# Reworked hand-over from the projection phase to the attention loop: first score row, first value chunk, exponential order and prologue loads

A Trainium2 kernel in raw Bass, reviewed for correctness before it was run.

## The reference

~~~python
import numpy as np
import jax
import jax.numpy as jnp
def _softmax(x, axis=-1):
    return jax.nn.softmax(x, axis=axis)
def _gelu(x):
    return jax.nn.gelu(x, approximate=True)
def _silu(x):
    return jax.nn.silu(x)
def _sigmoid(x):
    return jax.nn.sigmoid(x)
def _layernorm(x, axis=-1, eps=1e-5):
    m = jnp.mean(x, axis=axis, keepdims=True)
    v = jnp.var(x, axis=axis, keepdims=True)
    return (x - m) / jnp.sqrt(v + eps)
def _scatter_add(tgt, idx, src, axis=0):
    return tgt.at[idx].add(src)
def _segment_sum(src, seg, n):
    return jax.ops.segment_sum(src, seg, n)
kernel_name = 'mk_adj_resnorm_d1_adj_1024_4cbaf3'
def setup_inputs(seed: int = 0):
    np.random.seed(seed)
    _w = jnp.asarray
    def _rec_inputs():
        import jax
        import jax.numpy as jnp
        _gk = jax.random.key(seed)
        x = -0.0002928 + 1 * jax.random.normal(jax.random.fold_in(_gk, 1), (4096, 1024), jnp.float32)
        _w = (1.0 + jnp.arange(4096, dtype=jnp.float32)) ** -0.5
        _w = _w / _w.mean()
        _pij = jnp.clip(0.0078125 * _w[:, None] * _w[None, :], 0.0, 1.0)
        _a = jax.random.uniform(jax.random.fold_in(_gk, 2), (4096, 4096)) < _pij
        _af = _a.astype(jnp.float32)
        adj = _af
        return x, adj
    x, adj = _rec_inputs()
    def _L0_gnn_setup():
        import jax, jax.numpy as jnp
        import numpy as np
        N = 4096
        D_IN = 1024
        H = 16
        DH = D_IN // H
        ALPHA = 0.2
        MASK_VAL = -65500.0
        key = jax.random.key(seed)
        ks = jax.random.split(key, 7)
        x = jax.random.normal(ks[0], (N, D_IN), dtype=jnp.float32)
        adj = jax.random.randint(ks[1], (N, N), 0, 2).astype(jnp.float32)
        s = 1.0 / np.sqrt(D_IN)
        W_seq = jax.random.normal(ks[2], (D_IN, D_IN), dtype=jnp.float32) * s
        a1 = jax.random.normal(ks[3], (DH,), dtype=jnp.float32) / np.sqrt(DH)
        a2 = jax.random.normal(ks[4], (DH,), dtype=jnp.float32) / np.sqrt(DH)
        W_out = jax.random.normal(ks[5], (D_IN, D_IN), dtype=jnp.float32) * s
        b_out = jax.random.normal(ks[6], (D_IN,), dtype=jnp.float32) * 0.01
        return {'x': x, 'adj': adj, 'W_seq': W_seq, 'a1': a1, 'a2': a2, 'W_out': W_out, 'b_out': b_out}
    _L0_gnn_all = _L0_gnn_setup()
    _L0_gnn_in = {k: v for k, v in _L0_gnn_all.items() if k in ('W_seq', 'a1', 'a2', 'W_out', 'b_out', )}
    del _L0_gnn_all
    return {
        "x": x,
        "adj": adj,
        "L0_gnn_W_seq": _L0_gnn_in["W_seq"],
        "L0_gnn_a1": _L0_gnn_in["a1"],
        "L0_gnn_a2": _L0_gnn_in["a2"],
        "L0_gnn_W_out": _L0_gnn_in["W_out"],
        "L0_gnn_b_out": _L0_gnn_in["b_out"],
    }
def reference(x, adj, L0_gnn_W_seq, L0_gnn_a1, L0_gnn_a2, L0_gnn_W_out, L0_gnn_b_out):
    import jax
    import jax.numpy as jnp
    def _L0_gnn_ref(x, adj, W_seq, a1, a2, W_out, b_out):
        import jax, jax.numpy as jnp
        import numpy as np
        N = 4096
        D_IN = 1024
        H = 16
        DH = D_IN // H
        ALPHA = 0.2
        MASK_VAL = -65500.0
        seq = (x @ W_seq).reshape(N, H, DH)
        score1 = jnp.einsum('nhd,d->hn', seq, a1)
        score2 = jnp.einsum('nhd,d->hn', seq, a2)
        scores = score1[:, :, None] + score2[:, None, :]
        scores = jax.nn.leaky_relu(scores, negative_slope=ALPHA)
        scores = scores + (1.0 - adj)[None, :, :] * MASK_VAL
        attn = jax.nn.softmax(scores, axis=-1)
        hidden = jnp.einsum('hij,jhd->ihd', attn, seq).reshape(N, D_IN)
        hidden = hidden @ W_out + b_out
        return jax.nn.elu(hidden)
    x = _layernorm(x + _L0_gnn_ref(x, adj, L0_gnn_W_seq, L0_gnn_a1, L0_gnn_a2, L0_gnn_W_out, L0_gnn_b_out), axis=-1)
    return x
_drawn_inputs = setup_inputs
def setup_inputs(seed=0):
    import zlib
    import numpy as np
    out = dict(_drawn_inputs(seed))
    spreads = {}
    factors = {'L0_gnn_b_out': 6.155}
    for name, (base, spread) in spreads.items():
        noise = np.random.default_rng([zlib.crc32(name.encode()), seed]).standard_normal(out[name].shape)
        drawn = base * np.exp(spread * noise) if base else spread * noise
        out[name] = jnp.asarray(drawn.astype(out[name].dtype))
    for name, factor in factors.items():
        out[name] = (out[name] * factor).astype(out[name].dtype)
    return out
~~~

## The kernel before

This version passed the check below.

Parts that the change does not touch are left out, as marked.

~~~python
import math
from contextlib import ExitStack
import concourse.bass as bass
from concourse import mybir
F32 = mybir.dt.float32
F16 = mybir.dt.float16
BF16 = mybir.dt.bfloat16
F8 = mybir.dt.float8e4
U8 = mybir.dt.uint8
I8 = mybir.dt.int8
U16 = mybir.dt.uint16
ALU = mybir.AluOpType
ACT = mybir.ActivationFunctionType
AX = mybir.AxisListType
P = 128
N, D, H = 4096, 1024, 16
DH = D // H
NT = N // P
KT = D // P
HALF = D // 2
HH = H // 2
BLK = 8
BN = BLK * P
NB = N // BN
G = H * NB
NQ = NT // 2
V1 = DH + 1
V2 = 2 * V1
CT = NT // NB
EPS = 1e-5
W_SCALE = 256.0
H_SCALE = 16.0
V_SCALE = 2.0 ** 15
MASK_ONE = 64.0
CMP_SLOTS = 4
SLOTS = 4
SLOT = [q % SLOTS for q in range(NQ)]
LAST_USE = [max(p - NQ for p in range(NQ + q) if SLOT[p % NQ] == SLOT[q]) for q in range(NQ)]
RS = 9
DMA = 16
def build(nc, x, adj, w_seq, a1, a2, w_out, b_out, out):
    seq_d = nc.dram_tensor("seq_d", (N, D), F32).ap()
    hid_d = nc.dram_tensor("hid_d", (2, N, D), F16).ap()
    wo_d = nc.dram_tensor("wo_d", (2, KT, P, D), F16).ap()
    col_d = nc.dram_tensor("col_d", (P, 2, H, NT), F32).ap()
    s1_d = nc.dram_tensor("s1_d", (H * NT, P), F32).ap()
# ... lines 47 to 55 left out
    with ctx:
        def sb(name, shape, dt, c=None):
            return (c or ctx).enter_context(nc.sbuf_tensor(name, shape, dt))
        def sem(name):
            return ctx.enter_context(nc.semaphore(name))
# ... lines 61 to 94 left out
        vcol = sb("vcol", [P, 2, CT], F32, ph3)
        den = sb("den", [P, 2, BLK], F32, ph3)
        amax = sb("amax", [P, H], F32, ph3)
        ginv = sb("ginv", [P, H], F32, ph3)
        ph3.close()
        tmpa = rhs[:, 0, 0:4 * H * NT // V2 // 2 + 2, :, :].rearrange("p a b c -> p (a b c)")[
            :, 0:4 * H * NT].bitcast(F32).rearrange("p (r h t) -> p r h t", r=2, t=NT)
        colB = rhs[:, 1, 0:4 * H * NT // V2 // 2 + 2, :, :].rearrange("p a b c -> p (a b c)")[
            :, 0:4 * H * NT].bitcast(F32).rearrange("p (r h t) -> p r h t", r=2, t=NT)
        hid_part = [mix.rearrange("p t c -> p (t c)").bitcast(F16).rearrange("p (t c) -> p t c", t=BLK)[
            :, :, V2 + i * DH:V2 + (i + 1) * DH] for i in range(2)]
        w_raw = adjT[:, NT - KT:NT, :].bitcast(F32)
        wo_raw = adjT[:, 0:4, 3 * N // 4:N].bitcast(F32)
        wo_part = [adjT[:, 4 + 2 * i:6 + 2 * i, 3 * N // 4:N].bitcast(F16) for i in range(2)]
        s1T = cmp[:, :, :, :].rearrange("p a b c -> p (a b c)")[:, 0:4 * 4 * P].bitcast(F32)\
            .rearrange("p (k c) -> p k c", k=4)
        ph13.close()
        ph4 = ExitStack()
        o_w = sb("o_w", [P, 2, KT, D], F16, ph4)
# ... lines 114 to 126 left out
        ph4.close()
        ps = ctx.enter_context(nc.psum_tensor("ps", [P, 8, HALF], F32))
        xT_ps = ps[:, 0:2, :].rearrange("p a c -> p (a c)")
        adjT_ps = [ps[:, 2 + b, :].bitcast(BF16).rearrange("p (g c) -> p g c", c=P) for b in range(2)]
        proj_ps = [ps[:, 4 + b, :] for b in range(4)]
        names = """ident_made a_loaded w_hi_made w_split
            degree_made lonely_made adj_fixed xT_written xhi_made xlo_made adjT_written adjT_act
            adjT_dve proj_written seq_copied seq_reduced prod_made score_made
            stat_made stat_reduced ginv_made expin_made exp_made s1T_written s1T_copied
            s1_stored col_stored cmp_act cmp_dve pos_made neg_made pos_used neg_used rhs_step
            bank_ready bank_free mixA_made parts_added hidden_step den_made den_step hout_made hid_stored stage_loaded
            wo_read wo_step wo_stored wo_loaded b_loaded
            half_made  o_written
            z_made e_in_made e_made y_made y2_made bn_made mv_made rstd_made nmr_made yn_made
            """.split()
        s = type("Sems", (), {n: sem(n) for n in names})
        x_loaded, adj_loaded, seq_stored, s1row_loaded, hT_loaded, \
            xres_loaded, o_stored = ([sem(f"{n}_{u}") for u in range(2)] for n in (
                "x_loaded", "adj_loaded", "seq_stored", "s1row_loaded", "hT_loaded", "xres_loaded", "o_stored"))
        w_loaded = [sem(f"w_loaded_{k}") for k in range(KT)]
        tally = {e: sem(e + "_tally") for e in ("sp", "pool", "act", "dve", "pe")}
        def wait_alone(eng, name, semaphore, value):
            eng.wait_ge(semaphore, value)
            eng.sem_inc(tally[name], 1)
        def row_loads(g, slot):
            return (g - slot) * (DMA // 2) + DMA
        block = ctx.enter_context(nc.Block())
        @block.sync
        def _(sp):
            sp.dma_start(a_row[:, 0, :], a1.partition_broadcast(P)).then_inc(s.a_loaded, DMA)
            sp.dma_start(a_row[:, 1, :], a2.partition_broadcast(P)).then_inc(s.a_loaded, DMA)
            for k in range(KT):
                sp.dma_start(w_raw[:, k, :], w_seq[k * P:(k + 1) * P, :]).then_inc(w_loaded[k], DMA)
                if k < 2:
                    sp.dma_start(xin[:, k, :], x_t[k, :, :]).then_inc(x_loaded[k], DMA)
            def load_x(r0, r1):
                with sp.Fori(r0, r1) as r:
                    for u in range(2):
                        sp.wait_ge(s.xT_written, 2 * r + u - 1)
                        sp.dma_start(xin[:, u, :], x_t[2 * r + u, :, :]).then_inc(x_loaded[u], DMA)
            load_x(1, 3 * NT // 8)
            sp.wait_ge(s.wo_stored, 2 * KT * DMA)
            load_x(3 * NT // 8, NT // 2)
            sp.wait_ge(s.s1T_copied, 1)
            sp.dma_start(s1_d.rearrange("(k r) c -> r k c", r=P), s1T).then_inc(s.s1_stored, DMA)
            for n in range(2):
                sp.wait_ge(seq_stored[n], (NT + 1) * DMA)
            sp.wait_ge(s.exp_made, 3)
            sp.dma_start(col_d, colB).then_inc(s.col_stored, DMA)
            def load_stage(head, part):
                sp.dma_start(stage[:, :, :], seq_ld[head, part, :, :, :]).then_inc(s.stage_loaded, DMA)
                sp.dma_start(col[:, :, :], col_d[:, :, head, bass.ds(part * CT, CT)]).then_inc(s.stage_loaded, DMA)
            sp.wait_ge(s.s1T_written, 1)
            sp.wait_ge(s.col_stored, DMA)
            load_stage(0, 0)
            sp.wait_ge(s.s1_stored, DMA)
            def load_row(g, slot):
                sp.dma_start(s1row[:, slot, :], s1_g[g, :].partition_broadcast(P)).then_inc(s1row_loaded[slot], DMA)
            load_row(0, 0)
            load_row(1, 1)
            for c in range(1, NB + 1):
                sp.wait_ge(s.rhs_step, RS * c)
                load_stage(c // NB, c % NB)
            def store_hidden(head, part, g):
                sp.wait_ge(s.hout_made, g + 1)
                for i in range(2):
                    sp.dma_start(hid_st[i, head, part, :, :, :], hid_part[i]).then_inc(s.hid_stored, DMA)
            def next_row(g, slot):
                wait_alone(sp, "sp", s.cmp_act, (g + 1) * (NT * 3 // 4))
                wait_alone(sp, "sp", s.cmp_dve, (g + 1) * (NT // 4))
                load_row(g + 2, slot)
            with sp.Fori(0, H - 2) as hd:
                for b in range(NB):
                    g, c = hd * NB + b, b + 5
                    store_hidden(hd, b, g)
                    next_row(g, b % 2)
                    sp.wait_ge(s.rhs_step, RS * (g + 5))
                    load_stage(hd + c // NB, c % NB)
            for g in range(G - 2 * NB, G - 1):
# ... lines 206 to 208 left out
                if g + 5 < G:
                    sp.wait_ge(s.rhs_step, RS * (g + 5))
                    load_stage((g + 5) // NB, (g + 5) % NB)
            sp.wait_ge(s.neg_made, NQ * G)
            sp.dma_start(o_w[:, :, :, :], wo_d.rearrange("i k p c -> p i k c")).then_inc(s.wo_loaded, DMA)
            sp.dma_start(b_row[:, :], b_out.partition_broadcast(P)).then_inc(s.b_loaded, DMA)
            def load_out(t, u):
                for i, dst in enumerate((hT_hi, hT_lo)):
# ... lines 217 to 231 left out
        def _(pool):
            for i, m in enumerate((ident_b, ident_f)):
                nc.gpsimd.memset(m[:, :], 0.0).then_inc(s.ident_made, 1)
                pool.wait_ge(s.ident_made, 2 * i + 1)
                nc.gpsimd.affine_select(out=m[:, :], in_=m[:, :], compare_op=ALU.not_equal, fill=1.0,
# ... lines 237 to 245 left out
            for k in range(KT):
# ... lines 247 to 249 left out
                pool.wait_ge(s.wo_read, (k + 1) * DMA)
                nc.gpsimd.tensor_scalar(wo_raw, wo_raw, W_SCALE, None, ALU.mult).then_inc(s.wo_step, 1)
                pool.wait_ge(s.wo_step, 3 * k + 1)
                if k:
                    pool.wait_ge(s.wo_stored, 2 * k * DMA)
                hi, lo = (w.rearrange("p i (a c) -> p i a c", a=2) for w in wo_part)
                whole = wo_raw.rearrange("p (i a) c -> p i a c", a=2)
                nc.gpsimd.tensor_copy(hi, whole).then_inc(s.wo_step, 1)
                pool.wait_ge(s.wo_step, 3 * k + 2)
                nc.gpsimd.tensor_tensor(lo, whole, hi, ALU.subtract).then_inc(s.wo_step, 1)
                pool.wait_ge(s.wo_step, 3 * k + 3)
                for i, part in enumerate(wo_part):
                    pool.dma_start(wo_d[i, k, :, :].rearrange("p (a c) -> p a c", a=2), part)\
                        .then_inc(s.wo_stored, DMA)
            load_adj(KT + 1, NT // 2)
            pool.wait_ge(s.stat_made, 2)
            nc.gpsimd.partition_all_reduce(stat_r[:, :, :], stat[:, :, :], P, bass.bass_isa.ReduceOp.max)\
                .then_inc(s.stat_reduced, 1)
            pool.wait_ge(s.exp_made, 3)
            pool.wait_ge(s.ginv_made, 2)
            def chunk(c, head, part, par):
                pool.wait_ge(s.stage_loaded, (c + 1) * 2 * DMA)
                if not isinstance(c, int):
                    wait_alone(pool, "pool", s.bank_ready, BLK * NB * (head - 1))
                ts = bass.ds(part * CT, CT)
                nc.gpsimd.tensor_tensor(vcol[:, :, :], col[:, :, :],
                                        ginv[:, bass.ds(head, 1)].unsqueeze(2).to_broadcast([P, 2, CT]),
                                        ALU.mult).then_inc(s.rhs_step, 1)
                pool.wait_ge(s.rhs_step, RS * c + 1)
                for br in range(2):
                    n = RS * c + 1 + 4 * br
                    nc.gpsimd.tensor_tensor(vbuf[:, :, 0:DH], stage[:, :, :],
                                            vcol[:, br, :].unsqueeze(2).to_broadcast([P, CT, DH]),
                                            ALU.mult).then_inc(s.rhs_step, 1)
                    nc.gpsimd.tensor_copy(vbuf[:, :, DH], col[:, br, :]).then_inc(s.rhs_step, 1)
                    pool.wait_ge(s.rhs_step, n + 2)
                    nc.gpsimd.tensor_copy(rhs[:, par, ts, br, 0:V1], vbuf[:, :, :]).then_inc(s.rhs_step, 1)
                    wait_alone(pool, "pool", s.rhs_step, n + 3)
                    nc.gpsimd.tensor_tensor(rhs[:, par, ts, br, V1:V2], vbuf[:, :, :],
                                            rhs[:, par, ts, br, 0:V1], ALU.subtract)\
                        .then_inc(s.rhs_step, 1)
                    pool.wait_ge(s.rhs_step, n + 4)
            for c in range(NB):
                chunk(c, 0, c, 0)
            def combine(g):
                pool.wait_ge(s.bank_free, BLK * (g + 2))
                both = mix[:, :, 0:DH]
                nc.gpsimd.tensor_tensor(both, both, mix[:, :, V1:V1 + DH], ALU.add)\
                    .then_inc(s.parts_added, 1)
                pool.wait_ge(s.parts_added, g + 1)
                wait_alone(pool, "pool", s.den_made, g + 1)
                nc.gpsimd.tensor_tensor(both, both,
                                        den[:, 1, :].unsqueeze(2).to_broadcast([P, BLK, DH]), ALU.mult)\
                    .then_inc(s.hidden_step, 1)
                wait_alone(pool, "pool", s.hidden_step, 2 * g + 1)
                nc.gpsimd.tensor_copy(hid_part[0], both).then_inc(s.hidden_step, 1)
                wait_alone(pool, "pool", s.hidden_step, 2 * g + 2)
                nc.gpsimd.tensor_tensor(hid_part[1], both, hid_part[0], ALU.subtract)\
                    .then_inc(s.hout_made, 1)
            for b in range(NB):
                chunk(b + NB, 1, b, 1)
                combine(b)
            with pool.Fori(1, H - 1) as hd:
                par = (hd + 1) % 2
                for b in range(NB):
                    chunk((hd + 1) * NB + b, hd + 1, b, par)
                    combine(hd * NB + b)
            for b in range(NB):
                combine((H - 1) * NB + b)
            pool.wait_ge(s.hid_stored, 2 * G * DMA)
            nc.gpsimd.memset(minus_half[:, :], -0.5).then_inc(s.half_made, 1)
            pool.wait_ge(s.half_made, 1)
            with pool.Fori(0, NT // 2) as r:
# ... lines 323 to 328 left out
        def _(act):
            for k in range(KT):
                act.wait_ge(w_loaded[k], DMA)
                nc.scalar.activation(w_hi[:, k, :], w_raw[:, k, :], ACT.Copy, scale=W_SCALE)\
                    .then_inc(s.w_hi_made, 1)
            def degrees(t, r, u):
                act.wait_ge(adj_loaded[u], (r + 1) * DMA)
                nc.scalar.activation(adj_in[:, u, :], adj_in[:, u, :], ACT.Copy,
                                     accum_out=degree[:, u:u + 1]).then_inc(s.degree_made, 1)
            def x_high(t, u):
                act.wait_ge(s.xT_written, t + 1)
                nc.scalar.activation(xT_hi[:, u, :], xT_ps, ACT.Copy).then_inc(s.xhi_made, 1)
            def adj_copy(t, g):
                act.wait_ge(s.adjT_written, 4 * t + g + 1)
                nc.scalar.activation(adjT[:, 8 * g:8 * g + 8, bass.ds(t * P, P)], adjT_ps[0],
                                     ACT.Copy).then_inc(s.adjT_act, 1)
            def seq_copy(t, u, n):
                act.wait_ge(s.proj_written, 2 * t + n + 1)
                act.wait_ge(s.seq_reduced, 2 * t + n + 1)
                act.wait_ge(seq_stored[n], (t + 1) * DMA)
                nc.scalar.activation(seq_o[:, n * HALF:(n + 1) * HALF], proj_ps[2 * u + n],
                                     ACT.Copy, scale=1.0 / W_SCALE).then_inc(s.seq_copied, 1)
                act.wait_ge(s.seq_copied, 2 * t + n + 1)
                act.dma_start(seq_st[t, :, n * HALF:(n + 1) * HALF],
                              seq_o[:, n * HALF:(n + 1) * HALF]).then_inc(seq_stored[n], DMA)
            def project_tile(t, r, u, more):
                adj_copy(t, 0)
# ... lines 356 to 364 left out
                for u in range(2):
                    project_tile(2 * r + u, r, u, True)
            for u in range(2):
                project_tile(NT - 2 + u, NT // 2 - 1, u, u == 0)
            act.wait_ge(s.s1T_written, 1)
            for n in range(2):
                act.wait_ge(seq_stored[n], (NT + 1) * DMA)
            nc.scalar.activation(s1T, ps[:, 0, :].rearrange("p (k c) -> p k c", k=4), ACT.Copy)\
                .then_inc(s.s1T_copied, 1)
            act.wait_ge(s.expin_made, 2)
            nc.scalar.activation(rowA[:, :, :], rowA[:, :, :], ACT.Exp).then_inc(s.exp_made, 1)
            nc.scalar.activation(rowC[:, :, :], rowC[:, :, :], ACT.Exp).then_inc(s.exp_made, 1)
            act.wait_ge(s.expin_made, 4)
            nc.scalar.activation(colB[:, :, :, :], colB[:, :, :, :], ACT.Exp).then_inc(s.exp_made, 1)
            act.wait_ge(s.s1_stored, DMA)
            def compare(slot_row, head, j, slot, jj):
                nc.scalar.activation(cmp[:, slot, jj, :].bitcast(I8), s1row[:, slot_row, :], ACT.Sign,
                                     scale=-1.0, bias=ns2[:, head, j:j + 1]).then_inc(s.cmp_act, 1)
            def pairs(g, head, slot_row, qs):
                for q in qs:
                    if q == 0:
                        act.wait_ge(s1row_loaded[slot_row], row_loads(g, slot_row))
                    if not (isinstance(g, int) and g == 0 and q < CMP_SLOTS):
                        wait_alone(act, "act", s.pos_made, NQ * g + q - CMP_SLOTS + 1)
                    compare(slot_row, head, 2 * q, q % CMP_SLOTS, 0)
                    if q % 2 == 0:
                        compare(slot_row, head, 2 * q + 1, q % CMP_SLOTS, 1)
            def evacuate(g, head, part):
                if not isinstance(g, int) or g > 0:
                    act.wait_ge(s.hid_stored, 2 * g * DMA)
                for k in range(BLK):
                    act.wait_ge(s.bank_ready, BLK * g + k + 1)
                    nc.scalar.activation(mix[:, k, :], ps[:, k, 0:V2], ACT.Copy,
                                         scale=rowA[:, head, bass.ds(part * BLK + k, 1)])\
                        .then_inc(s.mixA_made, 1)
            act.wait_ge(s.exp_made, 3)
            act.wait_ge(s.ginv_made, 1)
            early, late = range(CMP_SLOTS), range(CMP_SLOTS, NQ)
            pairs(0, 0, 0, range(NQ))
            pairs(1, 0, 1, early)
            evacuate(0, 0, 0)
            with act.Fori(0, H - 1) as hd:
                for b in range(1, NB + 1):
                    g, n = hd * NB + b, b + 1
                    head, part = hd + b // NB, b % NB
                    pairs(g, head, b % 2, late)
                    pairs(g + 1, hd + n // NB, n % 2, early)
                    evacuate(g, head, part)
            for g in range(G - NB + 1, G):
# ... lines 414 to 417 left out
            def output_tile(t, u):
                act.wait_ge(s.e_in_made, t + 1)
                nc.scalar.activation(ebuf[:, u, :], ebuf[:, u, :], ACT.Exp).then_inc(s.e_made, 1)
                act.wait_ge(s.nmr_made, t + 1)
                nc.scalar.activation(ybuf[:, u, :], ybuf[:, u, :], ACT.Identity,
                                     scale=rstd[:, u:u + 1], bias=nmr[:, u, 0:1]).then_inc(s.yn_made, 1)
                act.wait_ge(s.yn_made, t + 1)
                act.dma_start(out_t[t, :, :], ybuf[:, u, :]).then_inc(o_stored[u], DMA)
            with act.Fori(0, NT // 2) as r:
                for u in range(2):
                    output_tile(2 * r + u, u)
        @block.vector
        def _(dve):
# ... lines 431 to 454 left out
            def scores(t, n):
# ... lines 456 to 459 left out
                for v, dst in ((0, s1), (1, s2)):
                    i = 4 * t + 2 * n + v
                    nc.vector.tensor_tensor(pr, half, a_row[:, v, :].unsqueeze(1)
                                            .to_broadcast([P, HH, DH]), ALU.mult).then_inc(s.prod_made, 1)
                    dve.wait_ge(s.prod_made, i + 1)
                    nc.vector.tensor_reduce(dst[:, hs, bass.ds(t, 1)].rearrange("p h o -> p (h o)"),
                                            pr, AX.X, ALU.add).then_inc(s.score_made, 1)
                    dve.wait_ge(s.score_made, i + 1)
                nc.vector.tensor_reduce(smax[:, hs, bass.ds(t, 1)].rearrange("p h o -> p (h o)"),
# ... lines 469 to 482 left out
                    project_tile(2 * r + u, u, True)
            for u in range(2):
                project_tile(NT - 2 + u, u, u == 0)
            dve.wait_ge(s.seq_reduced, 2 * NT + 2)
            dve.wait_ge(s.score_made, 4 * NT)
            nc.vector.tensor_reduce(stat[:, 0, :], s2[:, :, :], AX.X, ALU.max).then_inc(s.stat_made, 1)
            nc.vector.tensor_reduce(stat[:, 1, :], smax[:, :, :], AX.X, ALU.max).then_inc(s.stat_made, 1)
            dve.wait_ge(s.stat_reduced, 1)
            dve.wait_ge(s.s1T_written, 1)
            for n in range(2):
                dve.wait_ge(seq_stored[n], (NT + 1) * DMA)
            top = stat_r[:, 0, :].unsqueeze(2).to_broadcast([P, H, NT])
            nc.vector.tensor_scalar(amax[:, :], stat_r[:, 1, :], 1e-30, None, ALU.max).then_inc(s.den_step, 1)
            nc.vector.tensor_tensor(tmpa[:, 0, :, :], s1[:, :, :], top, ALU.add).then_inc(s.den_step, 1)
            nc.vector.tensor_tensor(tmpa[:, 1, :, :], s2[:, :, :], top, ALU.subtract).then_inc(s.den_step, 1)
            dve.wait_ge(s.den_step, 3)
            nc.vector.tensor_scalar(rowA[:, :, :], tmpa[:, 0, :, :], 0.8, 0.0, ALU.mult, ALU.min)\
                .then_inc(s.expin_made, 1)
            nc.vector.tensor_scalar(rowC[:, :, :], tmpa[:, 0, :, :], -0.8, 0.0, ALU.mult, ALU.min)\
                .then_inc(s.expin_made, 1)
            nc.vector.tensor_scalar(colB[:, 0, :, :], tmpa[:, 1, :, :], math.log(V_SCALE), None, ALU.add)\
                .then_inc(s.expin_made, 1)
            nc.vector.tensor_scalar(colB[:, 1, :, :], tmpa[:, 1, :, :], 0.2, math.log(V_SCALE),
                                    ALU.mult, ALU.add).then_inc(s.expin_made, 1)
            nc.vector.tensor_scalar(ns2[:, :, :], s2[:, :, :], -1.0, None, ALU.mult).then_inc(s.ginv_made, 1)
            nc.vector.reciprocal(ginv[:, :], amax[:, :]).then_inc(s.ginv_made, 1)
            dve.wait_ge(s.exp_made, 3)
            nc.vector.sem_inc(s.bank_free, BLK)
            def compare(pair):
                g, head, part, row, q = pair
                if q == 1:
                    dve.wait_ge(s1row_loaded[row], row_loads(g, row))
                if not (isinstance(g, int) and g == 0 and q < CMP_SLOTS):
                    dve.wait_ge(s.pos_made, NQ * g + q - CMP_SLOTS + 1)
                nc.vector.tensor_scalar(cmp[:, q % CMP_SLOTS, 1, :], s1row[:, row, :],
                                        ns2[:, head, 2 * q + 1:2 * q + 2], MASK_ONE,
                                        ALU.is_gt, ALU.mult).then_inc(s.cmp_dve, 1)
            def adj_pair(part, q):
                return adjT[:, 2 * q:2 * q + 2, bass.ds(part * BN, BN)].bitcast(U16)
            def make_pos(pair):
                g, head, part, row, q = pair
                if q % 2 == 1:
                    dve.wait_ge(s.cmp_dve, NQ // 2 * g + q // 2 + 1)
                dve.wait_ge(s.cmp_act, 3 * NQ // 2 * g + 3 * (q // 2) + 2 + q % 2)
                last = LAST_USE[q]
                start = isinstance(g, int) and g == 0
                if not (start and last < 0):
                    dve.wait_ge(s.neg_made, NQ * g + last + 1)
                if last == -1:
                    if not start:
                        dve.wait_ge(s.bank_ready, BLK * g)
                elif not (start and last < 0):
                    dve.wait_ge(s.pos_used, (NQ - 1) * g + last + 1 + (last < 0))
                nc.vector.tensor_tensor(pos[:, SLOT[q], :, :].bitcast(U16), adj_pair(part, q),
                                        cmp[:, q % CMP_SLOTS, :, :].bitcast(U16),
                                        ALU.bitwise_and).then_inc(s.pos_made, 1)
            def make_neg(pair):
                g, head, part, row, q = pair
                last = LAST_USE[q]
                if last != -1 and not (isinstance(g, int) and g == 0 and last < 0):
                    dve.wait_ge(s.neg_used, (NQ - 1) * g + last + 1 + (last < 0))
                dve.wait_ge(s.pos_made, NQ * g + q + 1)
                nc.vector.tensor_tensor(neg[:, SLOT[q], :, :].bitcast(U16), adj_pair(part, q),
                                        pos[:, SLOT[q], :, :].bitcast(U16),
                                        ALU.bitwise_xor).then_inc(s.neg_made, 1)
            def masks(pairs):
                for i, pair in enumerate(pairs):
                    make_pos(pair)
# ... lines 551 to 555 left out
            def evacuate(g, head, part):
                for k in range(BLK):
                    dve.wait_ge(s.mixA_made, BLK * g + k + 1)
                    nc.vector.scalar_tensor_tensor(out=mix[:, k, :], in0=ps[:, k, V2:2 * V2],
                                                   scalar=rowC[:, head, bass.ds(part * BLK + k, 1)],
                                                   in1=mix[:, k, :], op0=ALU.mult, op1=ALU.add)\
                        .then_inc(s.bank_free, 1)
                dve.wait_ge(s.bank_free, BLK * (g + 2))
                if not (isinstance(g, int) and g == 0):
                    dve.wait_ge(s.hout_made, g)
                nc.vector.tensor_tensor(den[:, 0, :], mix[:, :, DH], mix[:, :, V1 + DH], ALU.add)\
                    .then_inc(s.den_step, 1)
                dve.wait_ge(s.den_step, 2 * g + 4)
                nc.vector.reciprocal(den[:, 1, :], den[:, 0, :]).then_inc(s.den_step, 1)
                dve.wait_ge(s.den_step, 2 * g + 5)
                nc.vector.tensor_scalar(den[:, 1, :], den[:, 1, :], amax[:, bass.ds(head, 1)], H_SCALE,
                                        ALU.mult, ALU.mult)\
                    .then_inc(s.den_made, 1)
            masks([(0, 0, 0, 0, q) for q in range(NQ)] + [(1, 0, 1, 1, q) for q in (0, 1)])
            evacuate(0, 0, 0)
            with dve.Fori(0, H - 1) as hd:
                for b in range(1, NB + 1):
                    g, n = hd * NB + b, b + 1
                    head, part = hd + b // NB, b % NB
                    masks([(g, head, part, b % 2, q) for q in range(2, NQ)]
                          + [(g + 1, hd + n // NB, n % NB, n % 2, q) for q in (0, 1)])
                    evacuate(g, head, part)
            for g in range(G - NB + 1, G):
                masks([(g, H - 1, g % NB, g % 2, q) for q in range(2, NQ)]
# ... lines 585 to 589 left out
            def output_tile(t, r, u):
                for n in range(2):
                    cs = slice(n * HALF, (n + 1) * HALF)
                    dve.wait_ge(s.o_written, 2 * t + n + 1)
                    nc.vector.scalar_tensor_tensor(out=zbuf[:, u, cs], in0=proj_ps[2 * u + n],
                                                   scalar=1.0 / (W_SCALE * H_SCALE), in1=b_row[:, cs],
                                                   op0=ALU.mult, op1=ALU.add).then_inc(s.z_made, 1)
                dve.wait_ge(s.z_made, 2 * t + 2)
                nc.vector.tensor_scalar(ebuf[:, u, :], zbuf[:, u, :], 0.0, None, ALU.min)\
# ... lines 599 to 626 left out
        def _(pe):
# ... lines 628 to 642 left out
            def transpose_x(t, r, u):
                pe.wait_ge(x_loaded[u], (r + 1) * DMA)
                transpose_rows(xin[:, u, :], s.xT_written)
            def transpose_adj(t, u, g):
                for i in range(8):
                    j = 8 * g + i
                    last = nc.tensor.transpose(adjT_ps[g % 2][:, i, :],
                                               adj_in[:, u, j * P:(j + 1) * P], ident_b[:, :])
                last.then_inc(s.adjT_written, 1)
            def project_tile(t, r, u, more):
                pe.wait_ge(s.adj_fixed, t + 1)
                pe.wait_ge(s.xlo_made, t + 1)
                transpose_adj(t, u, 0)
                transpose_adj(t, u, 1)
                project(2 * u, xT_hi[:, u, :], xT_lo[:, u, :], w_hi, w_lo, 0).then_inc(s.proj_written, 1)
                pe.wait_ge(s.adjT_act, 2 * t + 1)
                transpose_adj(t, u, 2)
                pe.wait_ge(s.adjT_dve, 2 * t + 1)
                transpose_adj(t, u, 3)
                if more:
                    transpose_x(t + 1, r + u, 1 - u)
                project(2 * u + 1, xT_hi[:, u, :], xT_lo[:, u, :], w_hi, w_lo, 1).then_inc(s.proj_written, 1)
            transpose_x(0, 0, 0)
            pe.wait_ge(s.w_split, KT)
            with pe.Fori(0, NT // 2 - 1) as r:
                for u in range(2):
                    project_tile(2 * r + u, r, u, True)
            for u in range(2):
                project_tile(NT - 2 + u, NT // 2 - 1, u, u == 0)
            pe.wait_ge(s.seq_reduced, 2 * NT + 2)
            for k in range(4):
                last = nc.tensor.transpose(ps[:, 0, k * P:(k + 1) * P],
                                           s1[:, 4 * k:4 * k + 4, :].rearrange("p h t -> p (h t)"),
                                           ident_f[:, :])
            last.then_inc(s.s1T_written, 1)
            pe.wait_ge(s.s1T_copied, 1)
            pe.wait_ge(s.seq_copied, 2 * NT)
            def mm(k, m, sl, jj, par, j, br, start, stop):
                return nc.tensor.matmul(ps[:, k, br * V2:(br + 1) * V2],
                                        m[:, sl, jj, k * P:(k + 1) * P].bitcast(F8),
                                        rhs[:, par, j, br, :], start=start, stop=stop,
                                        skip_group_check=True)
            def chunk_made(hp, par, c):
                wait_alone(pe, "pe", s.rhs_step, RS * (NB * (2 * hp + par) + c + 1))
            with pe.Fori(0, H // 2) as hp:
                for par in range(2):
                    with pe.Fori(0, NB) as b:
                        g = (2 * hp + par) * NB + b
                        chunk_made(hp, par, 0)
                        wait_alone(pe, "pe", s.neg_made, NQ * g + 1)
                        for k in range(BLK):
                            wait_alone(pe, "pe", s.bank_free, BLK * g + k + 1)
                            for jj in range(2):
                                p_ = mm(k, pos, SLOT[0], jj, par, jj, 0, jj == 0, False)
                            if k == BLK - 1:
                                p_.then_inc(s.pos_used, 1)
                            for jj in range(2):
                                n_ = mm(k, neg, SLOT[0], jj, par, jj, 1, False, False)
                        n_.then_inc(s.neg_used, 1)
                        for q in range(1, NQ - 1):
                            sl = SLOT[q]
                            if q % (NQ // NB) == 0:
                                chunk_made(hp, par, q * NB // NQ)
                            wait_alone(pe, "pe", s.pos_made, NQ * g + q + 1)
                            for jj in range(2):
                                for k in range(BLK):
                                    last = mm(k, pos, sl, jj, par, 2 * q + jj, 0, False, False)
                            last.then_inc(s.pos_used, 1)
                            wait_alone(pe, "pe", s.neg_made, NQ * g + q + 1)
                            for jj in range(2):
                                for k in range(BLK):
                                    last = mm(k, neg, sl, jj, par, 2 * q + jj, 1, False, False)
                            last.then_inc(s.neg_used, 1)
                        q, sl = NQ - 1, SLOT[NQ - 1]
                        wait_alone(pe, "pe", s.neg_made, NQ * g + q + 1)
                        for k in range(BLK):
                            for jj in range(2):
                                mm(k, pos, sl, jj, par, 2 * q + jj, 0, False, False)
                            for jj in range(2):
                                last = mm(k, neg, sl, jj, par, 2 * q + jj, 1, False, jj == 1)
                            last.then_inc(s.bank_ready, 1)
            def output_tile(t, r, u):
                pe.wait_ge(hT_loaded[u], 2 * (r + 1) * DMA)
# ... lines 726 to 737 left out
_INS = ["x", "adj", "L0_gnn_W_seq", "L0_gnn_a1", "L0_gnn_a2", "L0_gnn_W_out", "L0_gnn_b_out"]
def kernel(**inputs):
# ... lines 740 to 744 left out
    for name in _INS:
        a = _np.ascontiguousarray(inputs[name])
        arrays[f"in_{name}"] = a
        args.append(nc.dram_tensor(f"in_{name}", a.shape, mybir.dt.from_np(a.dtype), kind="ExternalInput").ap())
    out = nc.dram_tensor("out", (N, D), F32, kind="ExternalOutput").ap()
# ... lines 750 to 753 left out
~~~

## The change

The change shortens the idle stretch between the projections and the first attention matmul. The first score row is built on chip by transposing a broadcast column of `s1` and copying it from PSUM, rather than going through DRAM. Head 0's `seq` values are loaded early into unused space of `rhs[:, 1]`. The first value chunk is made by VectorE and ScalarE while GpSimd makes chunks 1 to 3, and the column exponentials move ahead of the row ones.

~~~diff
--- before.py
+++ after.py
@@ -100,8 +100,13 @@
         tmpa = rhs[:, 0, 0:4 * H * NT // V2 // 2 + 2, :, :].rearrange("p a b c -> p (a b c)")[
             :, 0:4 * H * NT].bitcast(F32).rearrange("p (r h t) -> p r h t", r=2, t=NT)
         colB = rhs[:, 1, 0:4 * H * NT // V2 // 2 + 2, :, :].rearrange("p a b c -> p (a b c)")[
             :, 0:4 * H * NT].bitcast(F32).rearrange("p (r h t) -> p r h t", r=2, t=NT)
+        spare = rhs[:, 1, :, :, :].rearrange("p t b c -> p (t b c)").bitcast(F32)
+        s0, s1_, s2_ = 2 * H * NT, 2 * H * NT + NT * DH, 2 * H * NT + NT * DH + 2 * CT * V1
+        seq0 = spare[:, s0:s1_].rearrange("p (t d) -> p t d", d=DH)
+        prod0 = spare[:, s1_:s2_].rearrange("p (b t c) -> p b t c", b=2, c=V1)
+        vcol0 = spare[:, s2_:s2_ + 2 * CT].rearrange("p (b t) -> p b t", b=2)
         hid_part = [mix.rearrange("p t c -> p (t c)").bitcast(F16).rearrange("p (t c) -> p t c", t=BLK)[
             :, :, V2 + i * DH:V2 + (i + 1) * DH] for i in range(2)]
         w_raw = adjT[:, NT - KT:NT, :].bitcast(F32)
         wo_raw = adjT[:, 0:4, 3 * N // 4:N].bitcast(F32)
@@ -132,9 +137,9 @@
         names = """ident_made a_loaded w_hi_made w_split
             degree_made lonely_made adj_fixed xT_written xhi_made xlo_made adjT_written adjT_act
             adjT_dve proj_written seq_copied seq_reduced prod_made score_made
             stat_made stat_reduced ginv_made expin_made exp_made s1T_written s1T_copied
-            s1_stored col_stored cmp_act cmp_dve pos_made neg_made pos_used neg_used rhs_step
+            s1_stored col_stored s1rep_written first_step first_hi first_made cmp_act cmp_dve pos_made neg_made pos_used neg_used rhs_step
             bank_ready bank_free mixA_made parts_added hidden_step den_made den_step hout_made hid_stored stage_loaded
             wo_read wo_step wo_stored wo_loaded b_loaded
             half_made  o_written
             z_made e_in_made e_made y_made y2_made bn_made mv_made rstd_made nmr_made yn_made
@@ -142,8 +147,9 @@
         s = type("Sems", (), {n: sem(n) for n in names})
         x_loaded, adj_loaded, seq_stored, s1row_loaded, hT_loaded, \
             xres_loaded, o_stored = ([sem(f"{n}_{u}") for u in range(2)] for n in (
                 "x_loaded", "adj_loaded", "seq_stored", "s1row_loaded", "hT_loaded", "xres_loaded", "o_stored"))
+        seq0_loaded = [sem(f"seq0_loaded_{c}") for c in range(NB)]
         w_loaded = [sem(f"w_loaded_{k}") for k in range(KT)]
         tally = {e: sem(e + "_tally") for e in ("sp", "pool", "act", "dve", "pe")}
         def wait_alone(eng, name, semaphore, value):
             eng.wait_ge(semaphore, value)
@@ -166,28 +172,30 @@
                         sp.dma_start(xin[:, u, :], x_t[2 * r + u, :, :]).then_inc(x_loaded[u], DMA)
             load_x(1, 3 * NT // 8)
             sp.wait_ge(s.wo_stored, 2 * KT * DMA)
             load_x(3 * NT // 8, NT // 2)
+            def load_seq0(c):
+                for n in range(2):
+                    sp.wait_ge(seq_stored[n], ((c + 1) * CT + 1) * DMA)
+                sp.dma_start(seq0[:, c * CT:(c + 1) * CT, :], seq_ld[0, c, :, :, :]).then_inc(seq0_loaded[c], DMA)
+            sp.wait_ge(s.proj_written, 2 * NT)
+            for c in range(NB - 1):
+                load_seq0(c)
             sp.wait_ge(s.s1T_copied, 1)
             sp.dma_start(s1_d.rearrange("(k r) c -> r k c", r=P), s1T).then_inc(s.s1_stored, DMA)
-            for n in range(2):
-                sp.wait_ge(seq_stored[n], (NT + 1) * DMA)
-            sp.wait_ge(s.exp_made, 3)
+            load_seq0(NB - 1)
+            sp.wait_ge(s.exp_made, 1)
             sp.dma_start(col_d, colB).then_inc(s.col_stored, DMA)
+            def load_row(g, slot):
+                sp.dma_start(s1row[:, slot, :], s1_g[g, :].partition_broadcast(P)).then_inc(s1row_loaded[slot], DMA)
             def load_stage(head, part):
                 sp.dma_start(stage[:, :, :], seq_ld[head, part, :, :, :]).then_inc(s.stage_loaded, DMA)
                 sp.dma_start(col[:, :, :], col_d[:, :, head, bass.ds(part * CT, CT)]).then_inc(s.stage_loaded, DMA)
+            sp.wait_ge(s.s1_stored, DMA)
+            load_row(1, 1)
             sp.wait_ge(s.s1T_written, 1)
             sp.wait_ge(s.col_stored, DMA)
-            load_stage(0, 0)
-            sp.wait_ge(s.s1_stored, DMA)
-            def load_row(g, slot):
-                sp.dma_start(s1row[:, slot, :], s1_g[g, :].partition_broadcast(P)).then_inc(s1row_loaded[slot], DMA)
-            load_row(0, 0)
-            load_row(1, 1)
-            for c in range(1, NB + 1):
-                sp.wait_ge(s.rhs_step, RS * c)
-                load_stage(c // NB, c % NB)
+            load_stage(1, 0)
             def store_hidden(head, part, g):
                 sp.wait_ge(s.hout_made, g + 1)
                 for i in range(2):
                     sp.dma_start(hid_st[i, head, part, :, :, :], hid_part[i]).then_inc(s.hid_stored, DMA)
@@ -264,33 +272,39 @@
             load_adj(KT + 1, NT // 2)
             pool.wait_ge(s.stat_made, 2)
             nc.gpsimd.partition_all_reduce(stat_r[:, :, :], stat[:, :, :], P, bass.bass_isa.ReduceOp.max)\
                 .then_inc(s.stat_reduced, 1)
-            pool.wait_ge(s.exp_made, 3)
-            pool.wait_ge(s.ginv_made, 2)
+            nc.gpsimd.sem_inc(s.rhs_step, RS)
+            pool.wait_ge(s.exp_made, 1)
+            pool.wait_ge(s.ginv_made, 1)
             def chunk(c, head, part, par):
-                pool.wait_ge(s.stage_loaded, (c + 1) * 2 * DMA)
+                if isinstance(c, int) and c < NB:
+                    pool.wait_ge(seq0_loaded[c], DMA)
+                    rows, cols = seq0[:, c * CT:(c + 1) * CT, :], colB[:, :, 0, c * CT:(c + 1) * CT]
+                else:
+                    pool.wait_ge(s.stage_loaded, (c - NB + 1) * 2 * DMA)
+                    rows, cols = stage[:, :, :], col[:, :, :]
                 if not isinstance(c, int):
                     wait_alone(pool, "pool", s.bank_ready, BLK * NB * (head - 1))
                 ts = bass.ds(part * CT, CT)
-                nc.gpsimd.tensor_tensor(vcol[:, :, :], col[:, :, :],
+                nc.gpsimd.tensor_tensor(vcol[:, :, :], cols,
                                         ginv[:, bass.ds(head, 1)].unsqueeze(2).to_broadcast([P, 2, CT]),
                                         ALU.mult).then_inc(s.rhs_step, 1)
                 pool.wait_ge(s.rhs_step, RS * c + 1)
                 for br in range(2):
                     n = RS * c + 1 + 4 * br
-                    nc.gpsimd.tensor_tensor(vbuf[:, :, 0:DH], stage[:, :, :],
+                    nc.gpsimd.tensor_tensor(vbuf[:, :, 0:DH], rows,
                                             vcol[:, br, :].unsqueeze(2).to_broadcast([P, CT, DH]),
                                             ALU.mult).then_inc(s.rhs_step, 1)
-                    nc.gpsimd.tensor_copy(vbuf[:, :, DH], col[:, br, :]).then_inc(s.rhs_step, 1)
+                    nc.gpsimd.tensor_copy(vbuf[:, :, DH], cols[:, br, :]).then_inc(s.rhs_step, 1)
                     pool.wait_ge(s.rhs_step, n + 2)
                     nc.gpsimd.tensor_copy(rhs[:, par, ts, br, 0:V1], vbuf[:, :, :]).then_inc(s.rhs_step, 1)
                     wait_alone(pool, "pool", s.rhs_step, n + 3)
                     nc.gpsimd.tensor_tensor(rhs[:, par, ts, br, V1:V2], vbuf[:, :, :],
                                             rhs[:, par, ts, br, 0:V1], ALU.subtract)\
                         .then_inc(s.rhs_step, 1)
                     pool.wait_ge(s.rhs_step, n + 4)
-            for c in range(NB):
+            for c in range(1, NB):
                 chunk(c, 0, c, 0)
             def combine(g):
                 pool.wait_ge(s.bank_free, BLK * (g + 2))
                 both = mix[:, :, 0:DH]
@@ -305,8 +319,9 @@
                 nc.gpsimd.tensor_copy(hid_part[0], both).then_inc(s.hidden_step, 1)
                 wait_alone(pool, "pool", s.hidden_step, 2 * g + 2)
                 nc.gpsimd.tensor_tensor(hid_part[1], both, hid_part[0], ALU.subtract)\
                     .then_inc(s.hout_made, 1)
+            pool.wait_ge(s.first_made, 2)
             for b in range(NB):
                 chunk(b + NB, 1, b, 1)
                 combine(b)
             with pool.Fori(1, H - 1) as hd:
@@ -370,13 +385,19 @@
             for n in range(2):
                 act.wait_ge(seq_stored[n], (NT + 1) * DMA)
             nc.scalar.activation(s1T, ps[:, 0, :].rearrange("p (k c) -> p k c", k=4), ACT.Copy)\
                 .then_inc(s.s1T_copied, 1)
+            act.wait_ge(s.s1rep_written, 1)
+            nc.scalar.activation(s1row[:, 0, :].rearrange("p (a c) -> p a c", a=2), ps[:, 1:3, :], ACT.Copy)\
+                .then_inc(s1row_loaded[0], DMA)
             act.wait_ge(s.expin_made, 2)
+            nc.scalar.activation(colB[:, :, :, :], colB[:, :, :, :], ACT.Exp).then_inc(s.exp_made, 1)
+            act.wait_ge(s.expin_made, 4)
             nc.scalar.activation(rowA[:, :, :], rowA[:, :, :], ACT.Exp).then_inc(s.exp_made, 1)
-            nc.scalar.activation(rowC[:, :, :], rowC[:, :, :], ACT.Exp).then_inc(s.exp_made, 1)
-            act.wait_ge(s.expin_made, 4)
-            nc.scalar.activation(colB[:, :, :, :], colB[:, :, :, :], ACT.Exp).then_inc(s.exp_made, 1)
+            for br in range(2):
+                act.wait_ge(s.first_step, 3 + br)
+                nc.scalar.activation(rhs[:, 0, 0:CT, br, 0:V1], prod0[:, br, :, :], ACT.Copy)\
+                    .then_inc(s.first_hi, 1)
             act.wait_ge(s.s1_stored, DMA)
             def compare(slot_row, head, j, slot, jj):
                 nc.scalar.activation(cmp[:, slot, jj, :].bitcast(I8), s1row[:, slot_row, :], ACT.Sign,
                                      scale=-1.0, bias=ns2[:, head, j:j + 1]).then_inc(s.cmp_act, 1)
@@ -396,13 +417,15 @@
                     act.wait_ge(s.bank_ready, BLK * g + k + 1)
                     nc.scalar.activation(mix[:, k, :], ps[:, k, 0:V2], ACT.Copy,
                                          scale=rowA[:, head, bass.ds(part * BLK + k, 1)])\
                         .then_inc(s.mixA_made, 1)
+            act.wait_ge(s.ginv_made, 2)
+            early, late = range(CMP_SLOTS), range(CMP_SLOTS, NQ)
+            pairs(0, 0, 0, early)
+            nc.scalar.activation(rowC[:, :, :], rowC[:, :, :], ACT.Exp).then_inc(s.exp_made, 1)
+            pairs(0, 0, 0, late)
+            pairs(1, 0, 1, early)
             act.wait_ge(s.exp_made, 3)
-            act.wait_ge(s.ginv_made, 1)
-            early, late = range(CMP_SLOTS), range(CMP_SLOTS, NQ)
-            pairs(0, 0, 0, range(NQ))
-            pairs(1, 0, 1, early)
             evacuate(0, 0, 0)
             with act.Fori(0, H - 1) as hd:
                 for b in range(1, NB + 1):
                     g, n = hd * NB + b, b + 1
@@ -488,27 +511,46 @@
             nc.vector.tensor_reduce(stat[:, 0, :], s2[:, :, :], AX.X, ALU.max).then_inc(s.stat_made, 1)
             nc.vector.tensor_reduce(stat[:, 1, :], smax[:, :, :], AX.X, ALU.max).then_inc(s.stat_made, 1)
             dve.wait_ge(s.stat_reduced, 1)
             dve.wait_ge(s.s1T_written, 1)
-            for n in range(2):
-                dve.wait_ge(seq_stored[n], (NT + 1) * DMA)
             top = stat_r[:, 0, :].unsqueeze(2).to_broadcast([P, H, NT])
+            nc.vector.tensor_tensor(tmpa[:, 1, :, :], s2[:, :, :], top, ALU.subtract).then_inc(s.den_step, 1)
             nc.vector.tensor_scalar(amax[:, :], stat_r[:, 1, :], 1e-30, None, ALU.max).then_inc(s.den_step, 1)
+            dve.wait_ge(s.den_step, 1)
+            nc.vector.tensor_scalar(colB[:, 0, :, :], tmpa[:, 1, :, :], math.log(V_SCALE), None, ALU.add)\
+                .then_inc(s.expin_made, 1)
+            nc.vector.tensor_scalar(colB[:, 1, :, :], tmpa[:, 1, :, :], 0.2, math.log(V_SCALE),
+                                    ALU.mult, ALU.add).then_inc(s.expin_made, 1)
+            dve.wait_ge(s.den_step, 2)
+            nc.vector.reciprocal(ginv[:, :], amax[:, :]).then_inc(s.ginv_made, 1)
             nc.vector.tensor_tensor(tmpa[:, 0, :, :], s1[:, :, :], top, ALU.add).then_inc(s.den_step, 1)
-            nc.vector.tensor_tensor(tmpa[:, 1, :, :], s2[:, :, :], top, ALU.subtract).then_inc(s.den_step, 1)
+            nc.vector.tensor_scalar(ns2[:, :, :], s2[:, :, :], -1.0, None, ALU.mult).then_inc(s.ginv_made, 1)
             dve.wait_ge(s.den_step, 3)
+            dve.wait_ge(s.s1rep_written, 1)
             nc.vector.tensor_scalar(rowA[:, :, :], tmpa[:, 0, :, :], 0.8, 0.0, ALU.mult, ALU.min)\
                 .then_inc(s.expin_made, 1)
             nc.vector.tensor_scalar(rowC[:, :, :], tmpa[:, 0, :, :], -0.8, 0.0, ALU.mult, ALU.min)\
                 .then_inc(s.expin_made, 1)
-            nc.vector.tensor_scalar(colB[:, 0, :, :], tmpa[:, 1, :, :], math.log(V_SCALE), None, ALU.add)\
-                .then_inc(s.expin_made, 1)
-            nc.vector.tensor_scalar(colB[:, 1, :, :], tmpa[:, 1, :, :], 0.2, math.log(V_SCALE),
-                                    ALU.mult, ALU.add).then_inc(s.expin_made, 1)
-            nc.vector.tensor_scalar(ns2[:, :, :], s2[:, :, :], -1.0, None, ALU.mult).then_inc(s.ginv_made, 1)
-            nc.vector.reciprocal(ginv[:, :], amax[:, :]).then_inc(s.ginv_made, 1)
-            dve.wait_ge(s.exp_made, 3)
+            dve.wait_ge(s.exp_made, 1)
+            dve.wait_ge(s.ginv_made, 1)
+            nc.vector.tensor_tensor(vcol0, colB[:, :, 0, 0:CT], ginv[:, 0:1].unsqueeze(2).to_broadcast([P, 2, CT]),
+                                    ALU.mult).then_inc(s.first_step, 1)
+            nc.vector.tensor_copy(prod0[:, :, :, DH], colB[:, :, 0, 0:CT]).then_inc(s.first_step, 1)
+            dve.wait_ge(s.first_step, 2)
+            dve.wait_ge(seq0_loaded[0], DMA)
+            for br in range(2):
+                nc.vector.tensor_tensor(prod0[:, br, :, 0:DH], seq0[:, 0:CT, :],
+                                        vcol0[:, br, :].unsqueeze(2).to_broadcast([P, CT, DH]),
+                                        ALU.mult).then_inc(s.first_step, 1)
+            for br in range(2):
+                dve.wait_ge(s.first_hi, br + 1)
+                nc.vector.tensor_tensor(rhs[:, 0, 0:CT, br, V1:V2], prod0[:, br, :, :],
+                                        rhs[:, 0, 0:CT, br, 0:V1], ALU.subtract).then_inc(s.first_made, 1)
+            dve.wait_ge(s.s1T_copied, 1)
+            dve.wait_ge(s1row_loaded[0], DMA)
             nc.vector.sem_inc(s.bank_free, BLK)
+            for n in range(2):
+                dve.wait_ge(seq_stored[n], (NT + 1) * DMA)
             def compare(pair):
                 g, head, part, row, q = pair
                 if q == 1:
                     dve.wait_ge(s1row_loaded[row], row_loads(g, row))
@@ -571,8 +613,9 @@
                 nc.vector.tensor_scalar(den[:, 1, :], den[:, 1, :], amax[:, bass.ds(head, 1)], H_SCALE,
                                         ALU.mult, ALU.mult)\
                     .then_inc(s.den_made, 1)
             masks([(0, 0, 0, 0, q) for q in range(NQ)] + [(1, 0, 1, 1, q) for q in (0, 1)])
+            dve.wait_ge(s.exp_made, 3)
             evacuate(0, 0, 0)
             with dve.Fori(0, H - 1) as hd:
                 for b in range(1, NB + 1):
                     g, n = hd * NB + b, b + 1
@@ -674,17 +717,26 @@
                 last = nc.tensor.transpose(ps[:, 0, k * P:(k + 1) * P],
                                            s1[:, 4 * k:4 * k + 4, :].rearrange("p h t -> p (h t)"),
                                            ident_f[:, :])
             last.then_inc(s.s1T_written, 1)
+            pe.wait_ge(s.xlo_made, NT)
+            pe.wait_ge(s.adjT_act, 2 * NT)
+            for k in range(BLK):
+                last = nc.tensor.transpose(ps[:, 1 + k // 4, k % 4 * P:(k % 4 + 1) * P],
+                                           s1[:, 0, k:k + 1].to_broadcast([P, P]), ident_f[:, :])
+            last.then_inc(s.s1rep_written, 1)
             pe.wait_ge(s.s1T_copied, 1)
+            pe.wait_ge(s1row_loaded[0], DMA)
+            pe.wait_ge(s.adjT_dve, 2 * NT)
             pe.wait_ge(s.seq_copied, 2 * NT)
             def mm(k, m, sl, jj, par, j, br, start, stop):
                 return nc.tensor.matmul(ps[:, k, br * V2:(br + 1) * V2],
                                         m[:, sl, jj, k * P:(k + 1) * P].bitcast(F8),
                                         rhs[:, par, j, br, :], start=start, stop=stop,
                                         skip_group_check=True)
             def chunk_made(hp, par, c):
                 wait_alone(pe, "pe", s.rhs_step, RS * (NB * (2 * hp + par) + c + 1))
+            pe.wait_ge(s.first_made, 2)
             with pe.Fori(0, H // 2) as hp:
                 for par in range(2):
                     with pe.Fori(0, NB) as b:
                         g = (2 * hp + par) * NB + b
~~~

## The check

The check is the build for the chip, then a run in the instruction-level simulator with its race detector on. The run must end, and the outputs must be finite and agree with the reference within bounds. The ways it can end:

A. it passes
B. a data race: two accesses to the same memory (SBUF, PSUM or DRAM) that nothing orders, a PSUM bank conflict among them
C. a semaphore race: a wait that different increments can meet, or an increment or clear that is not ordered with a wait and can change what the wait sees
D. deadlock or hang: instructions wait on each other for ever, whether the build finds the cycle, the simulator stops, or the run times out
E. NaN or inf turns up in an output or on the way
F. wrong values: finite, but they differ from the reference by more than the check allows
G. a read of memory that was never written or still holds another tile's data, or an access out of bounds
H. the build refuses the kernel: no space, an operand or instruction that the hardware rules do not allow, or a check of the builder such as low-precision accumulation
I. the chip stops the program with an error

## The review, before the run

**Overlay space.** One parity of `rhs` holds 32·2·130 = 8320 two-byte elements, or 4160 fp32. `colB` takes 0–1023, `seq0` 1024–3071, `prod0` 3072–4111 and `vcol0` 4112–4127. Everything fits without overlap. `tmpa` is 2048 two-byte elements of parity 0 and tiles 0–7 cover 2080, so GpSimd chunks 1–3 (tiles 8–31) miss it. ScalarE overwrites tiles 0–7 only after `expin_made` 4, when every read of `tmpa` is done.

**Reuse of `rhs[:, 1]` by head 1.** GpSimd waits `first_made` 2, which covers VectorE's reads of `seq0`, `prod0` and `vcol0`. ScalarE's reads of `prod0` are covered through `first_hi`. The store of `colB` is covered because chunk 4 waits `stage_loaded`, and that load follows `sp.wait_ge(s.col_stored, DMA)`. Chunks 1–3 are GpSimd's own and each ends on a wait.

**Chunk 0.** ScalarE waits `first_step` 3 and 4, which follow the denominator column (step 2) and the matching product. VectorE's subtraction waits `first_hi`. The matmuls wait `first_made` 2. All 130 columns of both branches are written.

**Counts.**
- `sem_inc(s.rhs_step, RS)` supplies chunk 0's 9, so chunk 1 waits for 10 and chunk 4 ends at 45, which is what SP awaits at g = 0.
- `stage_loaded` is rebased: chunk 4 waits 32, and chunk 63 waits 60·32 after exactly 60 load pairs.
- `den_step` still reaches 3 before the loop.
- `exp_made` 1 is `colB`, 2 is `rowA`, 3 is `rowC`. VectorE waits 3 before its first evacuation, and ScalarE waits 3 before its own.
- `ginv_made` 1 is `ginv` and 2 is `ns2`; GpSimd and ScalarE wait for the right ones.
- `s1row_loaded[0]` gets 16 from the activation, and `row_loads(2, 0)` = 32 after the next DMA. That DMA is behind `cmp_act` 24 and `cmp_dve` 8. Through `pos_made` and `pos_used` these imply that PE's wait at 16 has passed.

**PSUM.** The replicated row uses banks 1 and 2. Bank 1 was `xT_ps`, guarded by `xlo_made` NT. Bank 2 was `adjT_ps[0]`, guarded by `adjT_act` 2·NT, two copies per tile. The s1T copy reads bank 0 meanwhile. Before the attention matmuls PE waits `s1T_copied`, `s1row_loaded[0]`, `adjT_dve` and `seq_copied`, so every bank is drained.

**Layout of the row.** The transpose of `s1[:, 0, k:k+1].to_broadcast([P, P])` gives `s1[j, 0, k]` at column 128k + j on every partition. That is `s1_g[0]`. The copy across two banks repeats a form the kernel used for `xT_ps`.

**`s1`, `rowA` and `cmp`.** `dve.wait_ge(s.s1rep_written, 1)` keeps row writes behind the new reads of `s1`. s1T fills only slot 0 of `cmp`. ScalarE waits `s1_stored` before comparing, and VectorE writes only slots 1 and 3.

**Deadlock.** SP loads `seq0` parts 0–2 before it waits `s1T_copied`. PE makes the replicated row without waiting for ScalarE's s1T copy. The `rowC` exponential precedes the first comparisons that need `pos_made`. No cycle appears.

**Numerics.** The products, the high/low split and the fp32 row copy are the same operations as before, on other engines.

**Least trusted place.** VectorE's full `seq_stored` wait moved from before the `tmpa` and `colB` writes to after `bank_free`. SP also fills `seq0` after only `proj_written` and partial `seq_stored` counts. If `rhs` shares bytes with `seq_o` or the product buffer of phase 1, stores or reductions are still in flight there. The allocations are not shown. The added `proj_written` wait fits an overlap with PE-read operands. ScalarE keeps its full wait before writing `cmp`, which fits `seq_o` lying elsewhere than under `rhs`. GpSimd's writes, `prod0` and `vcol0` come after `exp_made` 1, hence after ScalarE's full `seq_stored` wait.

A smaller doubt is `.then_inc(s1row_loaded[0], DMA)` on an activation. The Trainium skill's "Trainium Kernel Development and Optimization" page gives compute increments as 1. The kernel already uses `sem_inc(s.bank_free, BLK)`, but that is a standalone increment.

Chances: A 0.68, B 0.14, C 0.03, D 0.03, E 0.01, F 0.03, G 0.02, H 0.05, I 0.01.

Forecast: A

## The result

The version passed the check.

## An earlier try

An earlier version of this change failed with a data race:

~~~text
RaceCondition: Single-core race (core 0)
WRITE(rhs) without proper synchronization with prior op READ(rhs) which is DVE instruction #501, but this WRITE is only synchronized with DVE instructions through #495.
Prior Instruction I-2997 : DVE TensorCopy out=[dt.float32@rhs_set+7296:[[8320, 128], [65, 16]]] in=[dt.float32@rhs_set+4160:[[8320, 128], [512, 2], [1, 8]]]  update:S[first_step]++1
Current Instruction I-731 :  PL TensorCopy wait:S[rhs_step]>=39 out=[dt.float16@rhs_set+8320:[[16640, 128], [260, 8], [1, 65]]] in=[dt.float32@vbuf_set:[[520, 128], [1, 520]]]  update:S[rhs_step]++1
~~~

From that version to this one:

~~~diff
--- before.py
+++ after.py
@@ -314,18 +314,19 @@
                 wait_alone(pool, "pool", s.den_made, g + 1)
                 nc.gpsimd.tensor_tensor(both, both,
                                         den[:, 1, :].unsqueeze(2).to_broadcast([P, BLK, DH]), ALU.mult)\
                     .then_inc(s.hidden_step, 1)
                 wait_alone(pool, "pool", s.hidden_step, 2 * g + 1)
                 nc.gpsimd.tensor_copy(hid_part[0], both).then_inc(s.hidden_step, 1)
                 wait_alone(pool, "pool", s.hidden_step, 2 * g + 2)
                 nc.gpsimd.tensor_tensor(hid_part[1], both, hid_part[0], ALU.subtract)\
                     .then_inc(s.hout_made, 1)
+            pool.wait_ge(s.first_made, 2)
             for b in range(NB):
                 chunk(b + NB, 1, b, 1)
                 combine(b)
             with pool.Fori(1, H - 1) as hd:
                 par = (hd + 1) % 2
                 for b in range(NB):
                     chunk((hd + 1) * NB + b, hd + 1, b, par)
                     combine(hd * NB + b)
             for b in range(NB):
~~~

## Which parts matter

Each of these was run through the same check:

- the change without its part at lines 268 to 284 (from `pool.wait_ge(s.exp_made, 3)`) of the kernel before: deadlocked ("DeadlockException: Deadlock detected! / simulate(): machine quiescent with 12 timeline(s) still parked — deadlock: /   core 0 I-1516: parked on SemWait { wait: SyncWait { sync_type: semaphore, id: 133, ant_name: Some("pos_made"), wait_mode: sem_ge_imm, wait_value: Some(5), wait_reg: None }, receive_overhead_ns: 4 }")
- the change without its part at lines 400 to 511 (from `act.wait_ge(s.exp_made, 3)`) of the kernel before: failed with a data race ("RaceCondition: Single-core race (core 0) / WRITE(s1) without proper synchronization with prior op READ(s1) which is PE instruction #2821, but this WRITE is only synchronized with PE instructions through #2820. / Prior Instruction I-5563 :  PE Matmult wait:S[adjT_act]>=64 out=[dt.float32@ps_set+512:[[4096, 128], [1, 128]]] in=[dt.float32@ident_f_set:[[128, 128], [1, 128]], dt.float32@s1_set:[[512, 128], [0, 128]]] start_tensor_calc=True stop_tensor_calc=True is_transpose=True tile_size=(128, 128) tile_position=(0, 0) ")

## Why

The riskiest place is the second use of `rhs[:, 1]`. In this version its bytes hold `colB`, `seq0`, `prod0` and `vcol0` while chunk 0 is built on VectorE and ScalarE. GpSimd then overwrites the same bytes with head 1's values, starting at `chunk(b + NB, 1, b, 1)` with b = 0.

What orders the two is `pool.wait_ge(s.first_made, 2)`, directly before that loop. VectorE gives the two `first_made` increments on its two subtractions. Each subtraction waits on `first_hi`, and each `first_hi` comes after ScalarE waited for `first_step` 3 or 4. So the wait covers `vcol0`, the denominator copy, both products and ScalarE's reads of `prod0`.

The earlier try lacked only this line, and it decides the point. The reported write waits on `rhs_step` >= 39, which is 9·4 + 1 + 2: chunk 4, first branch, the copy into parity 1. The prior read starts at fp32 offset 4160, the start of parity 1, and is VectorE's copy of `colB[:, :, 0, 0:CT]` into `prod0`. GpSimd was ordered with VectorE only through #495, and the read is #501. Its earlier waits, `exp_made` 1 and `ginv_made` 1, come from work before that copy.

The second place is `s1`. PE now reads it again for the replicated row. `dve.wait_ge(s.s1rep_written, 1)` stands before the `rowA` and `rowC` writes. With the part at lines 400 to 511 left out, the detector reports a write of `s1` against PE #2821. That read has a zero step, and its output starts at fp32 512, bank 1, so it is the first replicated transpose. The writer is not printed and the allocation of `rowA` and `rowC` is left out. That it is one of VectorE's row writes is an inference: ScalarE's exponential of `rowA` already stands behind its own `s1rep_written` wait.

The third place is the count base. `nc.gpsimd.sem_inc(s.rhs_step, RS)` stands in for chunk 0's nine steps, and `(c - NB + 1) * 2 * DMA` rebases the stage loads. With lines 268 to 284 left out the run deadlocks. The loop still starts at chunk 1, so GpSimd waits for `stage_loaded` 64. SP has issued one pair, worth 32, and next waits in `store_hidden` for `hout_made` 1. PE needs `rhs_step` 9, which nobody gives. VectorE's `make_pos` for q = 4 needs `pos_used` 1 from PE, and ScalarE at q = 8 needs `pos_made` 5. The printed parked wait is `pos_made` with value 5, which fits. The other eleven are not printed, so the rest of the chain is read from the code.

The PSUM order is read from the code. PE waits `xlo_made` NT and `adjT_act` 2·NT before it fills banks 1 and 2. It then waits `s1T_copied`, `s1row_loaded[0]`, `adjT_dve` and `seq_copied` before the first attention matmul. Dropping any of these was not run.

The values hold because the products, the high part and the remainder are the same operations as before, and column 128k + j of the replicated row is `s1[j, 0, k]`.

The evidence does not settle how much room the moved `seq_stored` waits have. The pass says that no conflict was reported and that the outputs agreed, with the allocations left out above. Whether every new wait is needed was not run.

## On a chip

The pass does not show how a chip handles `.then_inc(s1row_loaded[0], DMA)`, a step of 16 attached to a ScalarE instruction. The Trainium skill, "Trainium Kernel Development and Optimization", gives 16 as the step for DMA semaphores and 1 for compute semaphores. No run shown was made on a chip.

## The review in hindsight

The forecast was right. The step that decided it was "GpSimd waits `first_made` 2, which covers VectorE's reads of `seq0`, `prod0` and `vcol0`", and the earlier try shows that without that wait the kernel races. The review also named `dve.wait_ge(s.s1rep_written, 1)` as what guards `s1`. It counted chunk 0's nine steps and the rebased `stage_loaded` against their waits. The two runs with a part left out failed in those areas.

There is one small gap. For `colB` the review named the store to DRAM but not VectorE's reads. The read that raced in the earlier try was VectorE's copy from `colB` into `prod0`. The same wait covers it, so the conclusion stands, but the list of readers was not complete.

The place called least trusted, the moved `seq_stored` waits, raised no report. The doubt was fair, since the allocations it depends on are left out above.

## What to carry to other kernels

When scratch data is laid over a buffer that a later phase fills, list every reader of each view on every engine. For each of those readers find the wait that puts the first overwriting write behind it; a wait for an earlier result of the same engine does not cover its later reads. When one engine takes over the first trip of another's loop, recount both the semaphore it no longer raises and the loads it no longer consumes. A new read of an old buffer also needs an order against whatever overwrites that buffer next.
